# A change to a kernel

A Trainium2 kernel in raw Bass. Each change is traced through the code before it is run; then its result is given, and at the end why.

## The inputs

From the reference program:

~~~python
kernel_name = 'mk_audio_tower_d1_tok_audfeat512_r4_da5b27'
~~~

The reference program's inputs, by name, type and shape:

~~~text
x: float32 [32, 750, 128]
L0_tok_W: float32 [2048, 128]
L0_tok_b: float32 [128]
L0_tok_gamma: float32 [128]
L0_tok_beta: float32 [128]
L0_attn_gamma: float32 [128]
L0_attn_w_qkv: float32 [128, 1536]
L0_attn_b_qkv: float32 [1536]
L0_attn_w_a: float32 [128, 512]
L0_attn_b_a: float32 [512]
L0_attn_w_out: float32 [512, 128]
L0_attn_b_out: float32 [128]
L0_ffn_router_w: float32 [16, 128]
L0_ffn_router_b: float32 [16]
L0_ffn_w1: float32 [16, 512, 128]
L0_ffn_b1: float32 [16, 512]
L0_ffn_w2: float32 [16, 128, 512]
L0_ffn_b2: float32 [16, 128]
~~~

## The kernel

This version passes the check below. Parts that the changes do not touch are left out, as marked.

~~~python
from contextlib import ExitStack
import concourse.bass as bass
from concourse import mybir
F32 = mybir.dt.float32
F32R = mybir.dt.float32r
U32 = mybir.dt.uint32
I32 = mybir.dt.int32
ALU = mybir.AluOpType
ACT = mybir.ActivationFunctionType
AX_X = mybir.AxisListType.X
BATCH, SEQ, D = 32, 750, 128
TOKEN_SIZE, STRIDE = 16, 8
WIN = (SEQ - TOKEN_SIZE) // STRIDE + 1
CELLS = WIN + TOKEN_SIZE // STRIDE - 1
HALVES = TOKEN_SIZE // STRIDE
HEADS, DH = 8, 64
INNER = HEADS * DH
CHUNKS = INNER // 128
EXPERTS, FF = 16, 512
FFC = FF // 128
TOKENS = BATCH * WIN
GB = 4
GROUPS = BATCH // GB
GT = GB * WIN
BLOCK = 128
CAP = TOKENS + BLOCK
CAP += -CAP % BLOCK
BLOCKS = (2 * TOKENS + EXPERTS * (BLOCK - 1)) // BLOCK
DUMMY = EXPERTS * CAP
ROW = D + 2
NO_ROW = 2 * TOKENS
PACKED = 6
TABLE = BLOCKS + 2 * PACKED
EPS = 1e-5
LOG_CAP = 87.3
SCALE = DH ** -0.5
CONST = {}
CONST_COLS = 0
# ... lines 39 to 43 left out
ROWS = {}
ROWS_COLS = 0
# ... lines 46 to 48 left out
COLS = {}
COLS_COLS = 0
# ... lines 51 to 54 left out
SLOTS = 8
OUT_STEPS = 8
POOL_OUT = (1, 4)
OUT_ORDER = (0, 1, 2, 3, 4, 5, 6, 7)
PARTS = 4
OB = BATCH // OUT_STEPS
X_SPLIT = 2 * GB * CELLS
def at(n, size=1):
    return bass.ds(n, size) if not isinstance(n, int) else slice(n, n + size)
def build(nc, x, tok_w, proj_w, out_w, w1, w2, b2, consts, rows, cols, block_nos, out):
# ... lines 65 to 68 left out
    def sb(name, shape, dt=F32, stack=ctx):
        return stack.enter_context(nc.sbuf_tensor(name, shape, dt))
    def sem(name):
        return ctx.enter_context(nc.semaphore(name))
    with ctx:
# ... lines 74 to 76 left out
        def const_of(name, p=128):
            a, n = CONST[name]
            return const[0:p, a:a + n]
        def row_of(name):
            a, n = ROWS[name]
            return row[:, a:a + n]
        def col_of(name, i=0):
            return col[:, COLS[name][0] + i:COLS[name][0] + i + 1]
# ... lines 85 to 92 left out
        running = sb("running", [WIN, GB + 1, EXPERTS])
        XG = STRIDE * GB * CELLS
# ... lines 95 to 141 left out
        counts = sb("counts", [WIN, 2, GB, EXPERTS], stack=phase_2)
        xm = [sb(f"xm{u}", [WIN, 2, GB, ROW], stack=phase_2) for u in range(2)]
        xmT = sb("xmT", [128, GT], stack=phase_2)
# ... lines 145 to 154 left out
        chosen = sb("chosen", [WIN, 2, GB, EXPERTS], stack=phase_2)
        both = sb("both", [WIN, GB, EXPERTS], stack=phase_2)
        rank = sb("rank", [WIN, GB, EXPERTS], stack=phase_2)
        ranked = sb("ranked", [WIN, GB, EXPERTS], stack=phase_2)
        place = sb("place", [WIN, 2, GB, EXPERTS], stack=phase_2)
        place_8 = sb("place_8", [WIN, 2 * GB, 8], stack=phase_2)
        place_4 = sb("place_4", [WIN, 2 * GB, 4], stack=phase_2)
        place_2 = sb("place_2", [WIN, 2 * GB, 2], stack=phase_2)
        place_f = sb("place_f", [WIN, 2 * GB], stack=phase_2)
        place_u = [sb(f"place_u{u}", [WIN, 2 * GB], U32, phase_2) for u in range(2)]
# ... lines 165 to 194 left out
        bank = [ctx.enter_context(nc.psum_tensor(f"bank{i}", [128, 512], F32)) for i in range(8)]
        sorted_rows = nc.dram_tensor("sorted_rows", (DUMMY + BLOCK, ROW), F32).ap()
        results = nc.dram_tensor("results", (2 * TOKENS, D), F32).ap()
# ... lines 198 to 226 left out
        qT_done = sem("qT_done")
        xmT_done = sem("xmT_done")
        router_ps = sem("router_ps")
        logits_done = sem("logits_done")
        q_done = sem("q_done")
        kb_done = sem("kb_done")
# ... lines 233 to 235 left out
        sim_done = sem("sim_done")
        xm_done = sem("xm_done")
        h2_done = sem("h2_done")
        xmT_ps = sem("xmT_ps")
        both_done = sem("both_done")
        oT_done = sem("oT_done")
        prefix_ps = sem("prefix_ps")
        av_done = sem("av_done")
        xT_ps = sem("xT_ps")
        packed_done = sem("packed_done")
        xT_done = sem("xT_done")
        w1_done = sem("w1_done")
        hidden_ps = sem("hidden_ps")
# ... lines 249 to 259 left out
        clip_done = sem("clip_done")
        scan_done = sem("scan_done")
        cum_done = sem("cum_done")
        inv_done = sem("inv_done")
        neg_b_done = sem("neg_b_done")
        log_start_done = sem("log_start_done")
        counts_done = sem("counts_done")
        shift3_done = sem("shift3_done")
        xm_twice = sem("xm_twice")
        shifted_done = sem("shifted_done")
        exp_done = sem("exp_done")
        pad_done = sem("pad_done")
        running_done = sem("running_done")
# ... lines 273 to 277 left out
        base2_done = sem("base2_done")
        root2_done = sem("root2_done")
        length_done = sem("length_done")
        guarded_done = sem("guarded_done")
        inverse_done = sem("inverse_done")
        scale2_done = sem("scale2_done")
        hb_done = sem("hb_done")
        stat3_done = sem("stat3_done")
        dve_go = sem("dve_go")
        mv3_done = sem("mv3_done")
        var3_done = sem("var3_done")
        top_logit_done = sem("top_logit_done")
        sum_done = sem("sum_done")
# ... lines 291 to 296 left out
        place_done = sem("place_done")
        chosen_done = sem("chosen_done")
        table_step = sem("table_step")
        yg_done = sem("yg_done")
        rstd1_done = sem("rstd1_done")
        scaled_done = sem("scaled_done")
        pool_go = sem("pool_go")
        rank_done = sem("rank_done")
        ranked_done = sem("ranked_done")
        place_8_done = sem("place_8_done")
        place_4_done = sem("place_4_done")
        place_2_done = sem("place_2_done")
        place_f_done = sem("place_f_done")
        placed_done = sem("placed_done")
        rstd3_done = sem("rstd3_done")
        dest_done = sem("dest_done")
        xv_in1 = sem("xv_in1")
        tails_out0 = sem("tails_out0")
        tails_out1 = sem("tails_out1")
        x_in = (x_in0, x_in1)
        part_in = [sem(f"part_in{k}") for k in range(PARTS)]
        tails_out = (tails_out0, tails_out1)
        scattered = (scattered0, scattered1)
        xv_in = (xv_in0, xv_in1)
        xb_in = [sem(f"xb_in{u}") for u in range(SLOTS)]
# ... lines 322 to 324 left out
        ident_w = const[0:WIN, CONST["ident"][0]:CONST["ident"][0] + WIN]
# ... lines 326 to 330 left out
        first_row = const_of("first_row", WIN).rearrange("p (b e) -> p b e", b=GB)
        b_a = col[:, COLS["b_a"][0]:COLS["b_a"][0] + CHUNKS]
        b1_all = col[:, COLS["b1"][0]:COLS["b1"][0] + EXPERTS * FFC]
        router_w = col[:, COLS["router_w"][0]:COLS["router_w"][0] + EXPERTS]
        def w_part(k):
            n = TOKEN_SIZE * D // PARTS
            return slice(k * n, (k + 1) * n)
        def x_part(k):
            n = XG // PARTS
            return slice(k * n, (k + 1) * n)
        def pad_tails(eng, half):
            for e in range(half, EXPERTS, 2):
                start = eng.value_load(tail_at[0:1, e:e + 1], min_val=e * CAP, max_val=e * CAP + TOKENS)
                eng.dma_start(sorted_rows[bass.ds(start, BLOCK), :], pad[:]).then_inc(tails_out[half], 16)
        def load_results(eng, t):
            for k in OUT_ORDER:
                a = t * TOKENS + k * OB * WIN
                y = (y1, y2)[t][k]
                eng.dma_start(y[:], results[a:a + OB * WIN, :].rearrange("(b i) d -> i b d", i=WIN)).then_inc(y_in[k], 16)
        def add_results(eng, k):
            eng.wait_ge(y_in[k], 32)
            h = h_all[:, k * OB * D:(k + 1) * OB * D]
            f1, f2 = (y[k][:].rearrange("p b d -> p (b d)") for y in (y1, y2))
            eng.tensor_tensor(f1, f1, f2, ALU.add).then_inc(summed[k], 1)
            eng.wait_ge(summed[k], 1)
            eng.tensor_tensor(f1, f1, h, ALU.add).then_inc(summed[k], 1)
        def store_out(eng, half):
            for k in OUT_ORDER[half::2]:
                eng.wait_ge(summed[k], 2)
                eng.dma_start(out[k * OB:(k + 1) * OB].rearrange("b i d -> i b d"), y1[k][:]).then_inc(out_done, 16)
        def by_row(a):
            return a.rearrange("p (b d) -> p b d", b=GB)
        def each_row(name):
            return row_of(name).unsqueeze(1).to_broadcast([WIN, GB, D])
        def spread(a):
            return a.unsqueeze(2).to_broadcast([WIN, GB, EXPERTS])
# ... lines 367 to 393 left out
            def steps(j, slot, role, first):
                word = None
                if eng is not nc.gpsimd:
                    word = eng.value_load(packed[0:1, at(j - first)], min_val=0, max_val=EXPERTS ** PACKED - 1)
                def expert(i):
                    return word // EXPERTS ** (i + first) % EXPERTS
                for k in range(2 if role == 0 else 4):
                    step(j + k, (slot + k) % SLOTS, role if role == 2 else j + k, lambda lag: expert(k - lag))
# ... lines 402 to 408 left out
        def has_group(role, lag):
            return 0 <= role - lag < GROUPS
        def has_unit(role, c, lag):
            return 0 <= CHUNKS * role + c - lag < CHUNKS * GROUPS
        def has_block(role, lag):
            return 0 <= role - lag < BLOCKS
# ... lines 415 to 435 left out
            def stage_v(g, u):
                t = at(g * GT, GT)
                sp.dma_start(xv_hi[u][:].bitcast(F32), xsT_hi[:, t].bitcast(F32)).then_inc(xv_in[u], 16)
                sp.dma_start(xv_lo[u][:].bitcast(F32), xsT_lo[:, t].bitcast(F32)).then_inc(xv_in[u], 16)
# ... lines 440 to 462 left out
            def load_block(j, slot):
                start = sp.value_load(blk_row[0:1, at(j)], min_val=0, max_val=DUMMY)
                sp.dma_start(xb[slot][:], sorted_rows[bass.ds(start, BLOCK), :]).then_inc(xb_in[slot], 16)
# ... lines 466 to 481 left out
        def _(pe):
            def split_matmul(dst, w_hi, w_lo, m_hi, m_lo, first, last):
                pe.matmul(dst, w_hi, m_hi, start=first, stop=False)
                pe.matmul(dst, w_hi, m_lo, start=False, stop=False)
                return pe.matmul(dst, w_lo, m_hi, start=False, stop=last)
            def step(g, u, role):
                def windows(t, r, half):
                    return t[:].rearrange("p (r b n) -> p r b n", r=STRIDE, b=GB)[:, r, :, half:half + WIN]
                def main(r0, r1):
                    for r in range(r0, r1):
                        for half in range(HALVES):
                            w = slice((r * HALVES + half) * D, (r * HALVES + half + 1) * D)
                            mm = split_matmul(bank[u][:, 0:GT], tw_hi[:, w], tw_lo[:, w], windows(x_hi[u], r, half),
                                              windows(x_lo[u], r, half), r == 0 and half == 0,
                                              r == STRIDE - 1 and half == HALVES - 1)
                    return mm
# ... lines 498 to 528 left out
            def project(dst, first_col, g):
                w = slice(first_col, first_col + 128)
                t = at(g * GT, GT)
                return split_matmul(dst[:, 0:GT], pw_hi[:, w], pw_lo[:, w], xsT_hi[:, t], xsT_lo[:, t], True, True)
            def project_a(g, c):
                project(bank[0], 3 * INNER + c * 128, g).then_inc(a_done, 1)
            def project_v(u, b):
                t = slice(b * WIN, (b + 1) * WIN)
                w = slice(2 * INNER, 3 * INNER)
                pe.matmul(bank[5][0:WIN, :], xv_hi[u][:, t], pw_hi[:, w], start=True, stop=False)
                pe.matmul(bank[5][0:WIN, :], xv_lo[u][:, t], pw_hi[:, w], start=False, stop=False)
                pe.matmul(bank[5][0:WIN, :], xv_hi[u][:, t], pw_lo[:, w], start=False, stop=True).then_inc(v_done, 1)
            def start():
                pe.wait_ge(xsT_done, 2)
                pe.wait_ge(pw_done, 1)
                project_a(0, 0)
                pe.wait_ge(e_done, 1)
                project_a(0, 1)
                pe.wait_ge(xv_in0, 32)
                project_v(0, 0)
                pe.wait_ge(vT_done, 1)
                project_v(0, 1)
            def unit(g, u, role, c):
                n = g * CHUNKS + c
                if has_unit(role, c, -2):
                    pe.wait_ge(e_done, n + 2)
                    project_a(g if c + 2 < CHUNKS else g + 1, (c + 2) % CHUNKS)
                if c == 3 and has_group(role, 2):
                    pe.wait_ge(qT_done, n if has_unit(role, c, 1) else GROUPS * CHUNKS)
                    pe.wait_ge(xmT_done, g - 1)
                    for b in range(GB):
                        mm = pe.matmul(bank[1][0:WIN, GT + b * EXPERTS:GT + (b + 1) * EXPERTS], xmT[:, b * WIN:(b + 1) * WIN],
                                       router_w, start=True, stop=True)
                    mm.then_inc(router_ps, 1)
                if has_unit(role, c, 0):
                    if has_unit(role, c, 1):
                        pe.wait_ge(qT_done, n)
                    if c == 0 and has_group(role, 3):
                        pe.wait_ge(logits_done, g - 2)
                    project(bank[1], c * 128, g).then_inc(q_done, 1)
                    if has_unit(role, c, 1):
                        pe.wait_ge(kb_done, n)
                    project(bank[4], INNER + c * 128, g).then_inc(k_done, 1)
                if has_unit(role, c, 1):
                    pe.wait_ge(qT_done, n)
                    pe.wait_ge(kT_done, n)
                    if has_unit(role, c, 2):
                        pe.wait_ge(attn_done, n * 2 - 2)
                    for hd in range(2):
                        f = slice(hd * DH, (hd + 1) * DH)
                        for b in range(GB):
                            t = slice(b * WIN, (b + 1) * WIN)
                            mm = pe.matmul(bank[6 + hd][0:WIN, t], kT[(c + 1) % 2][f, t], qT[(c + 1) % 2][f, t],
                                           start=True, stop=True)
                        mm.then_inc(sim_done, 1)
                if c == 2 and has_group(role, 2):
                    pe.wait_ge(xm_done, g - 1)
                    pe.wait_ge(h2_done, g - 1)
                    for b in range(GB):
                        mm = pe.transpose(bank[3][:, b * WIN:(b + 1) * WIN], xm[u][:, 0, b, 0:D], ident_w)
                    mm.then_inc(xmT_ps, 1)
                if has_unit(role, c, -2) and (c + 2) // CHUNKS + role < GROUPS:
                    pe.wait_ge(vT_done, n + 2)
                    w = u if c < 2 else 1 - u
                    if c == 2:
                        pe.wait_ge(xv_in[w], g * 16 + (48 if u else 32))
                    project_v(w, (c + 2) % CHUNKS)
                if c == 1 and has_group(role, 3):
                    pe.wait_ge(both_done, g - 2)
                    pe.wait_ge(oT_done, n - 2 if has_unit(role, c, 3) else GROUPS * CHUNKS)
                    m = both[:].rearrange("p b e -> p (b e)")
                    pe.matmul(bank[2][0:WIN, GT:GT + GB * EXPERTS], const_of("before", WIN), m, start=True, stop=True)
                    pe.matmul(bank[2][0:WIN, GT + GB * EXPERTS:GT + 2 * GB * EXPERTS], const_of("ones", WIN), m, start=True,
                              stop=True).then_inc(prefix_ps, 1)
                if has_unit(role, c, 2):
                    pe.wait_ge(attn_done, n * 2 - 2)
                    if has_unit(role, c, 3):
# ... lines 606 to 609 left out
                    for hd in range(2):
                        h0 = (2 * ((c + 2) % CHUNKS) + hd) * DH
                        for b in range(GB):
                            t = slice(b * WIN, (b + 1) * WIN)
                            mm = pe.matmul(bank[2][hd * DH:(hd + 1) * DH, t], v[w][:, b, h0:h0 + DH],
                                           attnT[c % 2][:, hd, t], start=True, stop=True)
                    mm.then_inc(av_done, 1)
                if c == 2 and has_group(role, 1):
                    pe.wait_ge(oT_done, g * CHUNKS)
                    if has_group(role, 2):
                        pe.wait_ge(xmT_done, g - 1)
                    if role == 1:
                        pe.wait_ge(ow_in, 16)
# ... lines 623 to 628 left out
            def turn_block(j, slot):
                pe.transpose(bank[slot % 2][:, 0:BLOCK], xb[slot][:, 0:D], ident).then_inc(xT_ps, 1)
# ... lines 631 to 660 left out
        def _(act):
            act.preload_act_table_set("gelu_and_others")
            def split_hi(g, u):
                act.activation(x_hi[u][:], x_raw[u][:], ACT.Copy).then_inc(hi_done, 1)
# ... lines 665 to 673 left out
            def step(g, u, role):
# ... lines 675 to 690 left out
                if has_group(role, 3):
                    act.wait_ge(t2_done, g - 2)
                    act.activation(xsT_hi[:, at((g - 3) * GT, GT)], bank[3][:, 0:GT], ACT.Copy).then_inc(xsT_hi_done, 1)
            def exp_minus_a(c, k, reused):
                act.wait_ge(a_done, k + 1)
                if reused:
                    act.wait_ge(log_done, k - 1)
                act.activation(growth[c % 2][:], bank[0][:, 0:GT], ACT.Exp, bias=neg_b_a[:, c:c + 1], scale=-1.0).then_inc(e_done, 1)
            def log(c, k, reused):
                act.wait_ge(clip_done, k + 1)
                if reused:
                    act.wait_ge(scan_done, k)
                act.activation(log_growth[:, :, 1:WIN + 1], growth[c % 2][:].rearrange("p (b i) -> p b i", b=GB),
                               ACT.Ln).then_inc(log_done, 1)
            def cumulate(c, k, reused):
                act.wait_ge(scan_done, k + 1)
                if reused:
                    act.wait_ge(qT_done, k - 1)
                    act.wait_ge(kT_done, k - 1)
                act.activation(a_cum[c % 2][:], log_sum[:, :, 1:WIN + 1], ACT.Exp, scale=-1.0).then_inc(cum_done, 1)
                act.activation(a_inv[c % 2][:], log_sum[:, :, 1:WIN + 1], ACT.Exp).then_inc(inv_done, 1)
            def start():
                act.preload_act_table_set("natural_log_exp_and_others")
                act.wait_ge(main_done, GROUPS)
                act.wait_ge(neg_b_done, 1)
                act.wait_ge(log_start_done, 1)
                exp_minus_a(0, 0, False)
                exp_minus_a(1, 1, False)
                log(0, 0, False)
                cumulate(0, 0, False)
            def unit(g, u, role, c):
                n = g * CHUNKS + c
                if has_unit(role, c, -1):
                    log((c + 1) % CHUNKS, n + 1, True)
                if c == 2 and has_group(role, 3):
                    act.wait_ge(prefix_ps, g - 2)
                    if has_unit(role, c, 3):
                        act.wait_ge(av_done, n - 2)
                    act.activation(counts[:].rearrange("p t b e -> p (t b e)"), bank[2][0:WIN, GT:GT + 2 * GB * EXPERTS],
                                   ACT.Copy).then_inc(counts_done, 1)
                if has_unit(role, c, 3):
                    act.wait_ge(av_done, n - 2)
                    if c == 3 and has_group(role, 1):
                        act.wait_ge(proj_done, g)
                    act.activation(oT[(c + 1) % CHUNKS][:], bank[2][:, 0:GT], ACT.Copy).then_inc(oT_done, 1)
                if has_unit(role, c, -2):
                    exp_minus_a((c + 2) % CHUNKS, n + 2, True)
                if has_unit(role, c, -1):
                    cumulate((c + 1) % CHUNKS, n + 1, has_unit(role, c, 1))
                if has_unit(role, c, 0):
                    act.wait_ge(k_done, n + 1)
                    if has_unit(role, c, 2):
                        act.wait_ge(kT_done, n - 1)
                    act.activation(kb[c % 2][:], bank[4][:, 0:GT], ACT.Identity, bias=col_of("b_k", c)).then_inc(kb_done, 1)
                if c == 1 and has_group(role, 2):
                    act.wait_ge(shift3_done, g - 1)
                    if has_group(role, 3):
                        act.wait_ge(scattered[u], (g - u - 2) * (GB * 16) + 16)
                    for b in range(GB):
                        ins = act.activation(xm[u][:, 0, b, 0:D], h_all[:, at((g - 2) * (GB * D) + b * D, D)], ACT.Identity,
                                             bias=shift3[:, b:b + 1], scale=rstd3[:, b:b + 1])
                    ins.then_inc(xm_done, 1)
                if c == 2 and has_group(role, 2):
                    act.wait_ge(xmT_ps, g - 1)
                    act.activation(xmT[:], bank[3][:, 0:GT], ACT.Copy).then_inc(xmT_done, 1)
                if c == 3 and has_group(role, 2):
                    act.activation(xm[u][:, 1, :, 0:D], xm[u][:, 0, :, 0:D], ACT.Copy).then_inc(xm_twice, 1)
                if c == 3 and has_group(role, 2):
                    act.wait_ge(shifted_done, g - 1)
                    act.activation(expd[:], shifted[:], ACT.Exp).then_inc(exp_done, 1)
            tokenizer_and_attention(act, step, start, unit)
# ... lines 762 to 765 left out
            def block_step(j, slot, role, expert):
                if has_block(role, 0):
                    p = slot % 2
                    e = expert(0)
                    act.wait_ge(hidden_ps, j + 1)
                    for f in range(FFC):
                        ins = act.activation(hT[p][:, f, :], bank[4 + p][:, f * BLOCK:(f + 1) * BLOCK], ACT.Gelu,
                                             bias=b1_all[:, bass.ds(e * FFC + f, 1)])
                    ins.then_inc(hidden_done, 1)
            expert_steps(act, block_step)
            for u in range(SLOTS):
# ... lines 777 to 780 left out
        def _(dve):
# ... lines 782 to 785 left out
            def split_lo(g, u):
                dve.tensor_tensor(x_lo[u][:, X_SPLIT:], x_raw[u][:, X_SPLIT:], x_hi[u][:, X_SPLIT:].bitcast(F32),
                                  ALU.subtract).then_inc(lo_v_done, 1)
# ... lines 789 to 851 left out
            def clip(c, k):
                dve.wait_ge(e_done, k + 1)
                dve.tensor_scalar(growth[c % 2][:], growth[c % 2][:], 1.0, 1e10, ALU.add, ALU.min).then_inc(clip_done, 1)
            def scan(k, reused):
                dve.wait_ge(log_done, k + 1)
                if reused:
                    dve.wait_ge(inv_done, k)
                dve.tensor_tensor_scan(log_sum[:].rearrange("p b i -> p (b i)"), log_growth[:].rearrange("p b i -> p (b i)"),
                                       const_of("log_cap"), 0.0, ALU.add, ALU.min).then_inc(scan_done, 1)
            def store_v(w, b, count):
                dve.wait_ge(v_done, count)
                dve.tensor_tensor(v[w][:, b, :], bank[5][0:WIN, :], row_of("b_v"), ALU.add).then_inc(vT_done, 1)
            def start():
                dve.wait_ge(main_done, GROUPS)
                dve.memset(log_growth[:, :, 0:1], 0.0).then_inc(log_start_done, 1)
                clip(0, 0)
                clip(1, 1)
                scan(0, False)
                store_v(0, 0, 1)
                store_v(0, 1, 2)
            def unit(g, u, role, c):
                n = g * CHUNKS + c
                if has_unit(role, c, -1):
                    scan(n + 1, True)
                if has_unit(role, c, 0):
                    dve.wait_ge(q_done, n + 1)
                    dve.wait_ge(cum_done, n + 1)
                    dve.scalar_tensor_tensor(qT[c % 2][:], bank[1][:, 0:GT], col_of("b_q", c),
                                             a_cum[c % 2][:].rearrange("p b i -> p (b i)"), ALU.add, ALU.mult).then_inc(qT_done, 1)
                if c == 3 and has_group(role, 2):
                    router_logits(g, role)
                if has_unit(role, c, -2):
                    clip((c + 2) % CHUNKS, n + 2)
                def mask(hd):
                    dve.wait_ge(sim_done, n * 2 - 1 + hd)
                    if hd == 0 and has_unit(role, c, 3):
                        dve.wait_ge(av_done, n - 2)
                    dve.tensor_tensor(attnT[(c + 1) % 2][:, hd, :], bank[6 + hd][0:WIN, 0:GT], causal,
                                      ALU.mult).then_inc(attn_done, 1)
                if has_unit(role, c, 1):
                    mask(0)
                if has_unit(role, c, 0):
                    dve.wait_ge(kb_done, n + 1)
                    dve.wait_ge(inv_done, n + 1)
                    dve.scalar_tensor_tensor(kT[c % 2][:], a_inv[c % 2][:].rearrange("p b i -> p (b i)"), 1e8,
                                             kb[c % 2][:], ALU.min, ALU.mult).then_inc(kT_done, 1)
                if has_unit(role, c, 1):
                    mask(1)
                if has_unit(role, c, -2) and (c + 2) // CHUNKS + role < GROUPS:
                    store_v(u if c < 2 else 1 - u, (c + 2) % CHUNKS, n + 3)
                if c == 0 and has_group(role, 3):
                    choose(g, u)
                if c == 0 and has_group(role, 2):
                    statistics_3(g)
                if c == 3 and has_group(role, 1):
                    residual(g)
            def residual(g):
                dve.wait_ge(proj_done, g)
                dve.wait_ge(hb_done, g)
                h = at((g - 1) * (GB * D), GB * D)
                dve.tensor_tensor(h_all[:, h], bank[3][0:WIN, :], h_all[:, h], ALU.add).then_inc(h2_done, 1)
                dve.wait_ge(const_in, 48)
                dve.wait_ge(h2_done, g)
                for b in range(GB):
                    ins = dve.bn_stats(stat3[:, b, :], h_all[:, at((g - 1) * (GB * D) + b * D, D)])
                ins.then_inc(stat3_done, 1)
            def statistics_3(g):
                dve.wait_ge(stat3_done, g - 1)
                dve.sem_inc(dve_go, 1)
                for b in range(GB):
                    ins = dve.bn_aggr(mv3[:, b, :], stat3[:, b, :])
                ins.then_inc(mv3_done, 1)
                dve.wait_ge(mv3_done, g - 1)
                dve.tensor_scalar(neg_mean3[:], mv3[:, :, 0], -1.0, None, ALU.mult)
                dve.tensor_scalar(var3[:], mv3[:, :, 1], EPS, None, ALU.add).then_inc(var3_done, 1)
            def router_logits(g, role):
                dve.wait_ge(router_ps, g - 1)
                if has_group(role, 0):
                    dve.wait_ge(q_done, (g + 1) * CHUNKS)
                dve.tensor_tensor(logits[:].rearrange("p b e -> p (b e)"), bank[1][0:WIN, GT:GT + GB * EXPERTS], row_of("router_b"),
                                  ALU.add).then_inc(logits_done, 1)
                dve.wait_ge(logits_done, g - 1)
                dve.tensor_reduce(top_logit[:], logits[:], AX_X, ALU.max).then_inc(top_logit_done, 1)
                dve.wait_ge(top_logit_done, g - 1)
                dve.tensor_tensor(shifted[:], logits[:], spread(top_logit[:]), ALU.subtract).then_inc(shifted_done, 1)
            def choose(g, u):
                dve.wait_ge(exp_done, g - 2)
                dve.tensor_reduce(exp_sum[:], expd[:], AX_X, ALU.add).then_inc(sum_done, 1)
                dve.wait_ge(sum_done, g - 2)
                dve.reciprocal(exp_rec[:], exp_sum[:]).then_inc(rec_done, 1)
                dve.wait_ge(rec_done, g - 2)
                dve.tensor_tensor(probs[:], expd[:], spread(exp_rec[:]), ALU.mult).then_inc(probs_done, 1)
                dve.wait_ge(const_in, 48)
                dve.wait_ge(probs_done, g - 2)
                for b in range(GB):
                    ins = dve.max(top8[:, b, :], probs[:, b, :])
                ins.then_inc(top8_done, 1)
                dve.wait_ge(const_in, 48)
                dve.wait_ge(top8_done, g - 2)
                for b in range(GB):
                    ins = dve.max_index(top8_at[:, b, :], top8[:, b, :], probs[:, b, :])
                ins.then_inc(top8_at_done, 1)
                dve.tensor_copy(xm[1 - u][:, :, :, D + 1], top8[:, :, 0:2].rearrange("p b t -> p t b")).then_inc(gates_done, 1)
                dve.wait_ge(top8_at_done, g - 2)
                dve.tensor_copy(top8_atf[:], top8_at[:]).then_inc(top8_atf_done, 1)
                dve.wait_ge(top8_atf_done, g - 2)
                dve.wait_ge(place_done, g - 2)
                for t in range(2):
                    ins = dve.tensor_tensor(chosen[:, t], expert_no, spread(top8_atf[:, :, t]), ALU.is_equal)
                ins.then_inc(chosen_done, 1)
                dve.wait_ge(chosen_done, g - 2)
                dve.tensor_tensor(both[:], chosen[:, 0], chosen[:, 1], ALU.add).then_inc(both_done, 1)
# ... lines 964 to 1008 left out
            def prepare(j, p, e):
                dve.tensor_copy(w1_blk[p][:], w1_all[:, bass.ds(e * FF, FF)]).then_inc(w1_done, 1)
                dve.wait_ge(xT_ps, j + 1)
                dve.tensor_copy(xbT[p][:], bank[p][:, 0:BLOCK]).then_inc(xT_done, 1)
            prepare(0, 0, dve.value_load(packed[0:1, 0:1], min_val=0, max_val=EXPERTS ** PACKED - 1) % EXPERTS)
            def block_step(j, slot, role, expert):
                if has_block(role, -1):
                    if has_block(role, 1):
                        dve.wait_ge(hidden_ps, j)
                    prepare(j + 1, (slot + 1) % 2, expert(-1))
                if has_block(role, 1):
                    p, last = (slot + 1) % 2, (slot - 1) % SLOTS
                    e = expert(1)
                    dve.wait_ge(y_ps, j)
                    dve.tensor_tensor(yb[p][:], bank[6 + p][:, 0:D], b2_all[:, bass.ds(e * D, D)], ALU.add).then_inc(yb_done, 1)
                    dve.wait_ge(yb_done, j)
                    dve.tensor_scalar(yg[last][:], yb[p][:], xb[last][:, D + 1:D + 2], None, ALU.mult).then_inc(yg_done, 1)
# ... lines 1026 to 1030 left out
        def _(pool):
            def split_lo(g, u):
                pool.tensor_tensor(x_lo[u][:, 0:X_SPLIT], x_raw[u][:, 0:X_SPLIT], x_hi[u][:, 0:X_SPLIT].bitcast(F32),
                                   ALU.subtract).then_inc(lo_p_done, 1)
# ... lines 1035 to 1041 left out
            def step(g, u, role):
                if has_group(role, 1):
# ... lines 1044 to 1047 left out
                    pool.wait_ge(rstd1_done, g)
                    pool.tensor_tensor(shift1[:], neg_mean1[:], rstd1[:], ALU.mult).then_inc(shift1_done, 1)
                if has_group(role, 2):
                    pool.wait_ge(base2_done, g - 1)
# ... lines 1052 to 1055 left out
                if has_group(role, 1):
                    pool.wait_ge(normed_done, g)
                    pool.tensor_tensor(by_row(scaled[:]), by_row(normed[1 - u][:]), each_row("gamma"), ALU.mult).then_inc(scaled_done, 1)
                    pool.wait_ge(scaled_done, g)
                    pool.tensor_tensor(by_row(h_all[:, at((g - 1) * (GB * D), GB * D)]), by_row(scaled[:]), each_row("beta"), ALU.add).then_inc(h_done, 1)
            def scatter(g, u, batches):
                for b in batches:
                    for t in range(2):
                        pool.indirect_dma_start(sorted_rows, bass.IndirectOffsetOnAxis(ap=place_u[1 - u][:, t * GB + b:t * GB + b + 1], axis=0),
                                                xm[1 - u][:, t, b, :], None).then_inc(scattered[1 - u], 16)
            def start():
                pool.sem_inc(place_done, 1)
            def sort_group(g, u, role):
                pool.wait_ge(counts_done, g - 2)
                pool.wait_ge(running_done, (g - 3) * (GB + 1) + 1)
                pool.sem_inc(pool_go, 1)
                pool.tensor_copy(running[:, 0, :], running[:, GB, :]).then_inc(running_done, 1)
                for b in range(GB):
                    pool.wait_ge(running_done, (g - 3) * (GB + 1) + 2 + b)
                    pool.tensor_tensor(running[:, b + 1, :], counts[:, 1, b, :], running[:, b, :], ALU.add).then_inc(running_done, 1)
                pool.tensor_tensor(rank[:], counts[:, 0], running[:, 0:GB, :], ALU.add).then_inc(rank_done, 1)
                pool.wait_ge(rank_done, g - 2)
                pool.tensor_tensor(ranked[:], rank[:], first_row, ALU.add).then_inc(ranked_done, 1)
                pool.wait_ge(ranked_done, g - 2)
                for t in range(2):
                    ins = pool.tensor_tensor(place[:, t], chosen[:, t], ranked[:], ALU.mult)
                ins.then_inc(place_done, 1)
                pool.wait_ge(place_done, g - 1)
                p = place[:].rearrange("p t b e -> p (t b) e")
                pool.tensor_tensor(place_8[:], p[:, :, 0:8], p[:, :, 8:16], ALU.add).then_inc(place_8_done, 1)
                pool.wait_ge(place_8_done, g - 2)
                pool.tensor_tensor(place_4[:], place_8[:, :, 0:4], place_8[:, :, 4:8], ALU.add).then_inc(place_4_done, 1)
                pool.wait_ge(place_4_done, g - 2)
                pool.tensor_tensor(place_2[:], place_4[:, :, 0:2], place_4[:, :, 2:4], ALU.add).then_inc(place_2_done, 1)
                pool.wait_ge(place_2_done, g - 2)
                pool.tensor_tensor(place_f[:], place_2[:, :, 0], place_2[:, :, 1], ALU.add).then_inc(place_f_done, 1)
                pool.wait_ge(place_f_done, g - 2)
                pool.sem_inc(pool_go, 1)
                pool.tensor_copy(place_u[1 - u][:], place_f[:]).then_inc(placed_done, 1)
            def unit(g, u, role, c):
                if c == 0 and has_group(role, 2):
                    pool.wait_ge(var3_done, g - 1)
                    pool.tensor_tensor(rstd3[:], var3[:], power[:, 0:GB], ALU.pow).then_inc(rstd3_done, 1)
                    pool.wait_ge(rstd3_done, g - 1)
                    pool.tensor_tensor(shift3[:], neg_mean3[:], rstd3[:], ALU.mult).then_inc(shift3_done, 1)
                if c == 0 and has_group(role, 0):
                    h = by_row(h_all[:, at(g * (GB * D), GB * D)])
                    pool.tensor_tensor(h, h, each_row("b_out"), ALU.add).then_inc(hb_done, 1)
                if c == 1 and has_group(role, 2):
                    if has_group(role, 3):
                        pool.wait_ge(scattered[u], (g - u - 2) * (GB * 16) + 16)
                        pool.sem_inc(pool_go, 1)
                    pool.tensor_copy(xm[u][:, :, :, D].bitcast(U32), result_row).then_inc(dest_done, 1)
                    pool.wait_ge(dest_done, g * 2 - 3)
                    pool.tensor_tensor(result_row, result_row, group_tokens, ALU.add).then_inc(dest_done, 1)
                    pool.wait_ge(dest_done, g * 2 - 2)
                if c == 2 and has_group(role, 3):
                    sort_group(g, u, role)
                    pool.wait_ge(placed_done, g - 2)
                    pool.wait_ge(gates_done, g - 2)
                    pool.wait_ge(dest_done, g * 2 - 4)
                    pool.wait_ge(xm_twice, g - 2)
                    pool.sem_inc(pool_go, 1)
                if c >= 2 and has_group(role, 3):
                    scatter(g, u, range(2 * c - 4, 2 * c - 2))
            tokenizer_and_attention(pool, step, start, unit)
            def block_step(j, slot, role, expert):
                if has_block(role, 1):
                    last = (slot - 1) % SLOTS
                    pool.wait_ge(yg_done, j)
                    pool.sem_inc(pool_go, 1)
                    pool.indirect_dma_start(results, bass.IndirectOffsetOnAxis(ap=xb[last][:, D:D + 1].bitcast(U32), axis=0),
                                            yg[last][:], None, bounds_check=NO_ROW - 1, oob_is_err=False).then_inc(y_out[last], 16)
# ... lines 1129 to 1131 left out
def shape_constants(np):
    f = np.float32
    i = np.arange(WIN)
    parts = {
        "ident": np.eye(128),
        "causal": np.tile(np.where(i[None, :] >= i[:, None], SCALE, 0.0), (1, GB)),
        "before": (i[:, None] < i[None, :]).astype(f),
        "ones": np.ones((WIN, WIN)),
        "log_cap": np.tile(np.where(np.arange(WIN + 1) == 0, 0.0, LOG_CAP), (128, GB)),
        "first_row": np.tile(np.arange(EXPERTS) * CAP, (128, GB)),
        "expert": np.tile(np.arange(EXPERTS), (128, GB)),
# ... lines 1143 to 1145 left out
        "power": np.tile(np.repeat([-0.5, 0.5], GB), (128, 1)),
# ... lines 1147 to 1151 left out
def kernel(x, L0_tok_W, L0_tok_b, L0_tok_gamma, L0_tok_beta, L0_attn_gamma, L0_attn_w_qkv, L0_attn_b_qkv, L0_attn_w_a,
# ... lines 1153 to 1156 left out
    def repeated(a, n):
        return np.broadcast_to(np.asarray(a).reshape(1, -1), (n, np.asarray(a).size))
    def columns(a):
        return np.asarray(a).reshape(-1, 128).T
    used = np.asarray(x)[:, :CELLS * STRIDE].reshape(GROUPS, GB, CELLS, STRIDE, D)
    rows = np.zeros((WIN, ROWS_COLS), np.float32)
    for name, a in (("gamma", L0_tok_gamma), ("beta", L0_tok_beta), ("b_out", L0_attn_b_out),
                    ("b_v", np.asarray(L0_attn_b_qkv)[2 * INNER:]), ("router_b", np.tile(L0_ffn_router_b, GB))):
# ... lines 1165 to 1185 left out
    args = [nc.dram_tensor(name, a.shape, mybir.dt.from_np(a.dtype), kind="ExternalInput").ap() for name, a in arrays.items()]
    out = nc.dram_tensor("out_dram", (BATCH, WIN, D), F32, kind="ExternalOutput").ap()
# ... lines 1188 to 1191 left out
~~~

## The check

Each version is built for the chip and then run in the instruction-level simulator with its race detector on. The run must end, and the outputs must be finite and agree with the reference within bounds. A version can fail by a data race, a semaphore race, a deadlock, NaN or inf, wrong values, a read of memory that it has not written, or a refusal by the build. The simulator fills memory that was never written with NaN and refuses most reads of bytes that still belong to an earlier tile. The race detector takes semaphore waits and drains, with what follows from them, as order. Queue order serves between TensorE's matmuls and transposes, except in the row-tile case below; on another engine it does not order a compute instruction's write after an earlier compute instruction's read, whatever the distance. It also counts as data races, when nothing orders them, two engines on one PSUM bank and 32-partition quadrant, reads included; two matmuls from different row tiles of one tiling mode into one bank and quadrant; and two Pool instructions in which different Q7 cores both read or both write the same 16 partitions, the cores being counted from each operand's start partition. A wait on an engine's compute instruction covers its earlier compute instructions. Most reads of SBUF or PSUM bytes last written under another tensor's name are refused, padding included.

## Change 1, to the kernel above

~~~diff
--- before.py
+++ after.py
@@ -300,19 +300,19 @@
         yg_done = sem("yg_done")
         rstd1_done = sem("rstd1_done")
         scaled_done = sem("scaled_done")
+        rstd3_done = sem("rstd3_done")
         pool_go = sem("pool_go")
+        dest_done = sem("dest_done")
+        placed_done = sem("placed_done")
+        tails_out0 = sem("tails_out0")
+        tails_out1 = sem("tails_out1")
+        xv_in1 = sem("xv_in1")
         rank_done = sem("rank_done")
         ranked_done = sem("ranked_done")
         place_8_done = sem("place_8_done")
         place_4_done = sem("place_4_done")
         place_2_done = sem("place_2_done")
         place_f_done = sem("place_f_done")
-        placed_done = sem("placed_done")
-        rstd3_done = sem("rstd3_done")
-        dest_done = sem("dest_done")
-        xv_in1 = sem("xv_in1")
-        tails_out0 = sem("tails_out0")
-        tails_out1 = sem("tails_out1")
         x_in = (x_in0, x_in1)
         part_in = [sem(f"part_in{k}") for k in range(PARTS)]
         tails_out = (tails_out0, tails_out1)
@@ -342,6 +342,37 @@
             for e in range(half, EXPERTS, 2):
                 start = eng.value_load(tail_at[0:1, e:e + 1], min_val=e * CAP, max_val=e * CAP + TOKENS)
                 eng.dma_start(sorted_rows[bass.ds(start, BLOCK), :], pad[:]).then_inc(tails_out[half], 16)
+        def sort_group(eng, g, u):
+            eng.wait_ge(counts_done, g - 2)
+            eng.wait_ge(running_done, (g - 3) * (GB + 1) + 1)
+            if eng is nc.gpsimd:
+                eng.sem_inc(pool_go, 1)
+            eng.tensor_copy(running[:, 0, :], running[:, GB, :]).then_inc(running_done, 1)
+            for b in range(GB):
+                eng.wait_ge(running_done, (g - 3) * (GB + 1) + 2 + b)
+                eng.tensor_tensor(running[:, b + 1, :], counts[:, 1, b, :], running[:, b, :], ALU.add).then_inc(running_done, 1)
+            eng.tensor_tensor(rank[:], counts[:, 0], running[:, 0:GB, :], ALU.add).then_inc(rank_done, 1)
+            eng.wait_ge(rank_done, g - 2)
+            eng.tensor_tensor(ranked[:], rank[:], first_row, ALU.add).then_inc(ranked_done, 1)
+            eng.wait_ge(ranked_done, g - 2)
+            for t in range(2):
+                ins = eng.tensor_tensor(place[:, t], chosen[:, t], ranked[:], ALU.mult)
+            ins.then_inc(place_done, 1)
+            eng.wait_ge(place_done, g - 1)
+            p = place[:].rearrange("p t b e -> p (t b) e")
+            eng.tensor_tensor(place_8[:], p[:, :, 0:8], p[:, :, 8:16], ALU.add).then_inc(place_8_done, 1)
+            eng.wait_ge(place_8_done, g - 2)
+            eng.tensor_tensor(place_4[:], place_8[:, :, 0:4], place_8[:, :, 4:8], ALU.add).then_inc(place_4_done, 1)
+            eng.wait_ge(place_4_done, g - 2)
+            eng.tensor_tensor(place_2[:], place_4[:, :, 0:2], place_4[:, :, 2:4], ALU.add).then_inc(place_2_done, 1)
+            eng.wait_ge(place_2_done, g - 2)
+            eng.tensor_tensor(place_f[:], place_2[:, :, 0], place_2[:, :, 1], ALU.add).then_inc(place_f_done, 1)
+            eng.wait_ge(place_f_done, g - 2)
+            if eng is nc.gpsimd:
+                eng.sem_inc(pool_go, 1)
+            eng.tensor_copy(place_u[1 - u][:], place_f[:]).then_inc(placed_done, 1)
+        def turned(role):
+            return bank[3] if role < GROUPS else bank[4]
         def load_results(eng, t):
             for k in OUT_ORDER:
                 a = t * TOKENS + k * OB * WIN
@@ -548,18 +579,20 @@
                 project_v(0, 0)
                 pe.wait_ge(vT_done, 1)
                 project_v(0, 1)
+            def router(g, queries, role):
+                pe.wait_ge(qT_done, queries)
+                pe.wait_ge(xmT_done, g - 1)
+                for b in range(GB):
+                    mm = pe.matmul(bank[1][0:WIN, GT + b * EXPERTS:GT + (b + 1) * EXPERTS], xmT[:, b * WIN:(b + 1) * WIN],
+                                   router_w, start=True, stop=True)
+                mm.then_inc(router_ps, 1)
             def unit(g, u, role, c):
                 n = g * CHUNKS + c
                 if has_unit(role, c, -2):
                     pe.wait_ge(e_done, n + 2)
                     project_a(g if c + 2 < CHUNKS else g + 1, (c + 2) % CHUNKS)
-                if c == 3 and has_group(role, 2):
-                    pe.wait_ge(qT_done, n if has_unit(role, c, 1) else GROUPS * CHUNKS)
-                    pe.wait_ge(xmT_done, g - 1)
-                    for b in range(GB):
-                        mm = pe.matmul(bank[1][0:WIN, GT + b * EXPERTS:GT + (b + 1) * EXPERTS], xmT[:, b * WIN:(b + 1) * WIN],
-                                       router_w, start=True, stop=True)
-                    mm.then_inc(router_ps, 1)
+                if c == 3 and role < GROUPS and has_group(role, 2):
+                    router(g, n, role)
                 if has_unit(role, c, 0):
                     if has_unit(role, c, 1):
                         pe.wait_ge(qT_done, n)
@@ -584,9 +617,13 @@
                 if c == 2 and has_group(role, 2):
                     pe.wait_ge(xm_done, g - 1)
                     pe.wait_ge(h2_done, g - 1)
+                    if role >= GROUPS:
+                        pe.wait_ge(kb_done, GROUPS * CHUNKS)
                     for b in range(GB):
-                        mm = pe.transpose(bank[3][:, b * WIN:(b + 1) * WIN], xm[u][:, 0, b, 0:D], ident_w)
+                        mm = pe.transpose(turned(role)[:, b * WIN:(b + 1) * WIN], xm[u][:, 0, b, 0:D], ident_w)
                     mm.then_inc(xmT_ps, 1)
+                    if role >= GROUPS:
+                        router(g, GROUPS * CHUNKS, role)
                 if has_unit(role, c, -2) and (c + 2) // CHUNKS + role < GROUPS:
                     pe.wait_ge(vT_done, n + 2)
                     w = u if c < 2 else 1 - u
@@ -722,10 +759,10 @@
                 n = g * CHUNKS + c
                 if has_unit(role, c, -1):
                     log((c + 1) % CHUNKS, n + 1, True)
-                if c == 2 and has_group(role, 3):
+                if c == (2 if role < GROUPS else 1) and has_group(role, 3):
                     act.wait_ge(prefix_ps, g - 2)
-                    if has_unit(role, c, 3):
-                        act.wait_ge(av_done, n - 2)
+                    if role <= GROUPS:
+                        act.wait_ge(av_done, n - 2 if role < GROUPS else GROUPS * CHUNKS)
                     act.activation(counts[:].rearrange("p t b e -> p (t b e)"), bank[2][0:WIN, GT:GT + 2 * GB * EXPERTS],
                                    ACT.Copy).then_inc(counts_done, 1)
                 if has_unit(role, c, 3):
@@ -752,7 +789,7 @@
                     ins.then_inc(xm_done, 1)
                 if c == 2 and has_group(role, 2):
                     act.wait_ge(xmT_ps, g - 1)
-                    act.activation(xmT[:], bank[3][:, 0:GT], ACT.Copy).then_inc(xmT_done, 1)
+                    act.activation(xmT[:], turned(role)[:, 0:GT], ACT.Copy).then_inc(xmT_done, 1)
                 if c == 3 and has_group(role, 2):
                     act.activation(xm[u][:, 1, :, 0:D], xm[u][:, 0, :, 0:D], ACT.Copy).then_inc(xm_twice, 1)
                 if c == 3 and has_group(role, 2):
@@ -903,6 +940,8 @@
                     choose(g, u)
                 if c == 0 and has_group(role, 2):
                     statistics_3(g)
+                if c == 1 and role >= GROUPS and has_group(role, 3):
+                    sort_group(dve, g, u)
                 if c == 3 and has_group(role, 1):
                     residual(g)
             def residual(g):
@@ -1065,33 +1104,6 @@
                                                 xm[1 - u][:, t, b, :], None).then_inc(scattered[1 - u], 16)
             def start():
                 pool.sem_inc(place_done, 1)
-            def sort_group(g, u, role):
-                pool.wait_ge(counts_done, g - 2)
-                pool.wait_ge(running_done, (g - 3) * (GB + 1) + 1)
-                pool.sem_inc(pool_go, 1)
-                pool.tensor_copy(running[:, 0, :], running[:, GB, :]).then_inc(running_done, 1)
-                for b in range(GB):
-                    pool.wait_ge(running_done, (g - 3) * (GB + 1) + 2 + b)
-                    pool.tensor_tensor(running[:, b + 1, :], counts[:, 1, b, :], running[:, b, :], ALU.add).then_inc(running_done, 1)
-                pool.tensor_tensor(rank[:], counts[:, 0], running[:, 0:GB, :], ALU.add).then_inc(rank_done, 1)
-                pool.wait_ge(rank_done, g - 2)
-                pool.tensor_tensor(ranked[:], rank[:], first_row, ALU.add).then_inc(ranked_done, 1)
-                pool.wait_ge(ranked_done, g - 2)
-                for t in range(2):
-                    ins = pool.tensor_tensor(place[:, t], chosen[:, t], ranked[:], ALU.mult)
-                ins.then_inc(place_done, 1)
-                pool.wait_ge(place_done, g - 1)
-                p = place[:].rearrange("p t b e -> p (t b) e")
-                pool.tensor_tensor(place_8[:], p[:, :, 0:8], p[:, :, 8:16], ALU.add).then_inc(place_8_done, 1)
-                pool.wait_ge(place_8_done, g - 2)
-                pool.tensor_tensor(place_4[:], place_8[:, :, 0:4], place_8[:, :, 4:8], ALU.add).then_inc(place_4_done, 1)
-                pool.wait_ge(place_4_done, g - 2)
-                pool.tensor_tensor(place_2[:], place_4[:, :, 0:2], place_4[:, :, 2:4], ALU.add).then_inc(place_2_done, 1)
-                pool.wait_ge(place_2_done, g - 2)
-                pool.tensor_tensor(place_f[:], place_2[:, :, 0], place_2[:, :, 1], ALU.add).then_inc(place_f_done, 1)
-                pool.wait_ge(place_f_done, g - 2)
-                pool.sem_inc(pool_go, 1)
-                pool.tensor_copy(place_u[1 - u][:], place_f[:]).then_inc(placed_done, 1)
             def unit(g, u, role, c):
                 if c == 0 and has_group(role, 2):
                     pool.wait_ge(var3_done, g - 1)
@@ -1110,7 +1122,8 @@
                     pool.tensor_tensor(result_row, result_row, group_tokens, ALU.add).then_inc(dest_done, 1)
                     pool.wait_ge(dest_done, g * 2 - 2)
                 if c == 2 and has_group(role, 3):
-                    sort_group(g, u, role)
+                    if role < GROUPS:
+                        sort_group(pool, g, u)
                     pool.wait_ge(placed_done, g - 2)
                     pool.wait_ge(gates_done, g - 2)
                     pool.wait_ge(dest_done, g * 2 - 4)
~~~

### Trace

1. The diff, hunk by hunk.
 - Semaphores: `rstd3_done`, `dest_done`, `placed_done`, `tails_out0/1` and `xv_in1` are declared earlier. No name is added or dropped.
 - `sort_group` moves out of Pool's block and takes `eng`. It touches `running`, `counts`, `chosen`, `first_row`, `rank`, `ranked`, `place*`, `place_u`. `turned(role)` picks bank 3 or bank 4.
 - PE: the router matmuls become `router(...)` (bank 1, cols 368 to 431), run at c=3 for role < 8 and at c=2 for role >= 8. The transposes go to `turned(role)` behind `kb_done`.
 - ACT: the counts copy (bank 2, cols 368 to 495) moves from c=2 to c=1 for role >= 8, with a changed `av_done` wait. The `xmT` copy reads `turned(role)`.
 - DVE: runs `sort_group` at c=1 for role >= 8.
 - Pool: sorts only for role < 8.

2. Numbers. WIN = 734//8+1 = 92, GT = 368, GROUPS = 8, CHUNKS = 4, giving 32 units. `has_group(role, 3)` holds for roles 3 to 10, `has_group(role, 2)` for 2 to 9. The changed placement matters at roles 8, 9 and 10. There n = 4g + c, so role 8 has n = 32 to 35.

3. Semaphore declarations. Lines 1129 to 1131 and others that might use the declaration order are left out, so any effect of the order is not judged. No printed line depends on it.

4. Bank 4 as transpose target. PE at role 8, c=2 waits `kb_done` 32. ACT increments `kb_done` after each read of bank 4, 32 in total, so the last key projection has been read. At role 9 the next transposes overwrite bank 4. PE has already waited `xmT_done` 7 inside `router` at role 8, which covers ACT's read. All writes stay within 368 columns. This hazard is closed by those two waits.

5. Router in the tail. Bank 1 cols 368+ were read by DVE's `router_logits` at role 7. PE at role 8, c=1 waits `both_done` 6, which DVE posts in `choose(8)`, later than its `logits_done` 6 wait. `qT_done` 32 closes the query half of the bank. `router_ps` gets 7 at role 8, and DVE at c=3 waits g-1 = 7. The counts agree.

6. Counts copy in the tail: can ACT reach it at c=1? In a middle trip, g=5, c=1, n=21, PE runs `pe.wait_ge(oT_done, n - 2 if has_unit(role, c, 3) else GROUPS * CHUNKS)`, a wait for 19. ACT's `oT_done` rises once per unit with lag 3: the first at n=3 makes 1, so the one at n makes n-2. Value 19 is made by ACT in the same unit, c=1. The counts copy comes later, at c=2. No cycle exists there.

7. Role 8, c=1, n=33. On PE, `has_group(8, 3)` holds. `has_unit(8, 1, 3)` is 0 <= 30 < 32, true. So PE waits `oT_done` >= 31 before the two prefix matmuls whose last carries `.then_inc(prefix_ps, 1)`, the sixth. No earlier place issues that sixth increment: roles 3 to 7 make five.

8. ACT at the same unit. The first block is off (`has_unit(8, 1, -1)` is 34 < 32, false). The next is `if c == (2 if role < GROUPS else 1) and has_group(role, 3):`, now true, with `act.wait_ge(prefix_ps, g - 2)`, a wait for 6. Only below it, in program order, stands `if has_unit(role, c, 3):` with the `oT` activation and `.then_inc(oT_done, 1)`, which would make 31.

9. Could `oT_done` stand at 31 already? ACT's unit n=32 (role 8, c=0) did unit 29 and made 30. The printed ACT `unit` has no other `oT_done` increment. So PE waits for 31, ACT's increment to 31 stands behind its wait for `prefix_ps` 6, and PE's sixth prefix stands behind the wait for 31.

10. The added `av_done` wait is a second knot. ACT at role 8 asks for `av_done` 32. PE makes the 32nd at n=33 (unit 31, lag 2), in the block after the prefix matmuls. That block is also behind PE's blocked wait. It adds no escape. PE's left-out lines 606 to 609 lie after the blocked wait and cannot release it.

11. DVE sort, for completeness. At role 8, DVE's `place` write is ordered after Pool's role 7 work through `place_done` 6 in `choose`, `counts_done` 6 and `running_done` 26, and no further than `place_done` 6. Pool's role 7 `place_8` read comes after its own `place_done` 6. Nothing printed makes DVE wait for that read, and `place_8_done` would then be raised by two engines without order. That would be a race. However, DVE's sort begins with `eng.wait_ge(counts_done, g - 2)`, 6, which ACT never posts, so the racing instructions are never reached.

12. Other operands. The DVE forms of `tensor_copy` and `tensor_tensor` on SBUF fp32, and the copy into U32 `place_u`, are elementwise work of a kind the Trainium skill gives to VectorE. Pool then waits `placed_done` 6 at role 8 and also stays blocked.

13. Weighing. Roles 0 to 7 keep their old order. At role 8, c=1, the cycle of PE (`oT_done` 31) and ACT (`prefix_ps` 6) holds on every schedule. The unordered `place` reuse is second and lies behind it. The forecast is a deadlock.

Verdict before the run: it deadlocks (chance of passing: 2 in 100).

### Result

The version deadlocked.

~~~text
DeadlockException: Deadlock detected!
simulate(): machine quiescent with 13 timeline(s) still parked — deadlock:
  Core 0: ACT waits for PE, PE waits for ACT.
  The program has branches, so an instruction said to be still to come may never run.
  Core 0: ACT is stuck at I-3578 (EventSemaphore, just before kernel.py:766): prefix_ps (Sem144) is 5 and must be >= 6. PE I-2215 (Matmult, kernel.py:638) would add 1, but comes 1 instruction after I-2214, where PE is stuck; 2 more instructions would add to it.
  Core 0: PE is stuck at I-2214 (Matmult, kernel.py:637): oT_done (Sem143) is 30 and must be >= 31. ACT I-3581 (Activation, kernel.py:772) would add 1, but comes 2 instructions after I-3578, where ACT is stuck; 1 more instruction would add to it.
  Core 0: PL is stuck at I-6499 (EventSemaphore, just before kernel.py:1103): placed_done (Sem208) is 5 and must be >= 6. DVE I-5472 (TensorCopy, kernel.py:373) would add 1, but comes 14 instructions after I-5447, where DVE is stuck; 2 more instructions would add to it.
  Core 0: DVE is stuck at I-5447 (EventSemaphore, just before kernel.py:350): counts_done (Sem168) is 5 and must be >= 6. ACT I-3579 (Activation, kernel.py:766) would add 1, but comes 1 instruction after I-3578, where ACT is stuck; 2 more instructions would add to it.
  Core 0: SP is stuck at I-153 (DMACopy, kernel.py:486): proj_done (Sem113) is 7 and must be >= 8. PE I-2256 (Matmult, kernel.py:662) would add 1, but comes 37 instructions after I-2214, where PE is stuck.
~~~

## Trying a fix

Steps 7 to 9 found it: ACT I-3578 needs `prefix_ps` 6 from PE I-2215, while PE I-2214 needs `oT_done` 31 from ACT I-3581. The tail copy must follow `oT`. Step 11's race also needs Pool's role 7 sort finished before DVE's sort.

~~~diff
--- before.py
+++ after.py
@@ -345,4 +345,6 @@
         def sort_group(eng, g, u):
             eng.wait_ge(counts_done, g - 2)
+            if eng is not nc.gpsimd:
+                eng.wait_ge(placed_done, g - 3)
             eng.wait_ge(running_done, (g - 3) * (GB + 1) + 1)
             if eng is nc.gpsimd:
@@ -760,5 +762,5 @@
                 if has_unit(role, c, -1):
                     log((c + 1) % CHUNKS, n + 1, True)
-                if c == (2 if role < GROUPS else 1) and has_group(role, 3):
+                def copy_counts():
                     act.wait_ge(prefix_ps, g - 2)
                     if role <= GROUPS:
@@ -766,4 +768,6 @@
                     act.activation(counts[:].rearrange("p t b e -> p (t b e)"), bank[2][0:WIN, GT:GT + 2 * GB * EXPERTS],
                                    ACT.Copy).then_inc(counts_done, 1)
+                if c == 2 and role < GROUPS and has_group(role, 3):
+                    copy_counts()
                 if has_unit(role, c, 3):
                     act.wait_ge(av_done, n - 2)
@@ -771,4 +775,6 @@
                         act.wait_ge(proj_done, g)
                     act.activation(oT[(c + 1) % CHUNKS][:], bank[2][:, 0:GT], ACT.Copy).then_inc(oT_done, 1)
+                if c == 1 and role >= GROUPS and has_group(role, 3):
+                    copy_counts()
                 if has_unit(role, c, -2):
                     exp_minus_a((c + 2) % CHUNKS, n + 2, True)
~~~

ACT now posts `oT_done` 31 first, so PE can issue the sixth prefix and the 32nd `av_done`; the copy then reads bank 2 after both. DVE's wait for `placed_done` 5 orders it after Pool's last sort, and 6 and 7 order its own reuse of `place_f`. The remaining risk is a left-out reader of `running`, or left-out PE lines 606 to 609. A pass is likely. Chance of passing: 83 in 100.

The patched version passed the check.

The run confirms that the cycle is gone and that no race shows, the left-out lines included; it was not run on a chip. The moved copy and the added `placed_done` wait were not tested apart. The patch cures the fault. In the tail it gives up the copy's place ahead of the `oT` activation, though not the move to c = 1, and any overlap of DVE's first sort with Pool's last one. The printed code shows no further place to mend.

## Why change 1 failed

The deciding rule shows in the messages: each engine meets its own waits in program order, so an increment that stands behind a wait cannot help to satisfy it. Before the change the counts copy stood at c = 2, after the c = 1 activation had posted its `oT_done`. A chip would hang too, since the Trainium skill's page "Debugging Trainium Hangs" names unsatisfiable semaphore waits as a cause.

The trace in hindsight. Steps 7 to 9 decided it, and they hold. Step 3 left the declaration order unjudged, and step 10 placed the left-out PE lines only by position; neither carries the verdict. Step 11's second fault is sound on the printed code: `place_done` 6 covers Pool's role 7 write of `place`, not its later `place_8` read. The failing version never reached it, so no run showed that race. The patched version closes it with `eng.wait_ge(placed_done, g - 3)` before DVE's sort.

To carry over. When a wait is moved earlier on an engine, list the increments that engine now posts behind it, and check whether the producer of the awaited count needs one of them, directly or through another engine, before it posts that count, the drain trips included. When work passes from one engine to another, check for each buffer what orders the new engine's first write after the old engine's last read.
